# A change to a kernel

A Trainium2 kernel in raw Bass. Each change is traced through the code before it is run; then its result is given, and at the end why.

## The kernel

This version passes the check below. Parts that the changes do not touch are left out, as marked.

~~~python
from contextlib import ExitStack
import concourse.bass as bass
from concourse import mybir
F32 = mybir.dt.float32
F16 = mybir.dt.float16
I32 = mybir.dt.int32
ALU = mybir.AluOpType
ACT = mybir.ActivationFunctionType
AX_X = mybir.AxisListType.X
P = 128
N = 64
D = 256
K = D // P
F = 4 * D
C = F // P
L = 3
LABELS = 16
R = 4
ROWS = R * P
EPS = 1e-5
SLOPE = 0.2
RING = 4
TEAM = 4
TURN = L * TEAM
MASKED = -1e30
SA = 16.0
SP = 256.0
SW = 64.0
SL = 16.0
FFN_LAG = 3
class Unit:
    def __init__(self, B, j, units):
        self.B, self.j, self.units = B, j, units
        self.fixed = isinstance(B, int)
        self.p = j // TEAM % L
    def there(self):
        return not self.fixed or 0 <= self.B * TURN + self.j < self.units
    def group(self):
        return self.B * TEAM + (self.j // TURN * TEAM + self.j % TEAM)
    def turns_of_two(self):
        return self.B * (TEAM // 2) + ((self.j // TURN * TEAM + self.j % TEAM) // 2 + 1)
    def ends(self):
        return self.p == L - 1 and self.there()
    def starts(self):
        return self.p == 0 and self.there()
    def done(self, each, n=0):
        if not self.fixed:
            return self.B * (TURN * each) + (self.j * each + n)
        k = self.B * TURN + self.j
        return min(max(k, 0), self.units) * each + (n if self.there() else 0)
def gnn_block(nc, x, adj, adjt_g, attn_w, attn_b, w1, b1, w2, b2, g1, g1_row, beta1, beta1_row, g2, beta2, wl, lab, out):
    G = x.shape[0] // ROWS
# ... lines 53 to 56 left out
    with ctx:
        def sb(name, shape, dt=F32):
            return ctx.enter_context(nc.sbuf_tensor(name, shape, dt))
        def psum(name, shape, dt=F32):
            return ctx.enter_context(nc.psum_tensor(name, shape, dt))
        def sem(name):
            return ctx.enter_context(nc.semaphore(name))
        w1_hi = sb("w1_hi", [P, L, K, F], F16)
        w1_lo = sb("w1_lo", [P, L, K, F], F16)
        w2_hi = sb("w2_hi", [P, L, C, D], F16)
        w2_lo = sb("w2_lo", [P, L, C, D], F16)
# ... lines 68 to 72 left out
        stage2 = sb("stage2", [P, C, D])
# ... lines 74 to 119 left out
        ht = [sb(f"ht{i}", [P, 2, K, ROWS], F16) for i in range(2)]
# ... lines 121 to 126 left out
        LN_Y, LN_U, LN_IN, LN_LAST = range(4)
# ... lines 128 to 131 left out
        rstd = sb("rstd", [P, 4, R])
        shift = sb("shift", [P, 4, R])
        x2 = [sb(f"x2_{i}", [P, R, D]) for i in range(2)]
        r_hi = sb("r_hi", [P, R, D], F16)
        r_lo = sb("r_lo", [P, R, D], F16)
# ... lines 137 to 141 left out
        last_n = stage1[0][:, 0, :].rearrange("p (r d) -> p r d", r=R)
# ... lines 143 to 146 left out
        ps_s = psum("ps_s", [P, K, ROWS], F16)
        ps_t = psum("ps_t", [P, 2 * ROWS], F16)
# ... lines 149 to 169 left out
        w2_hi_ready = sem("w2_hi_ready")
        w2_lo_ready = sem("w2_lo_ready")
# ... lines 172 to 208 left out
        h_hi_ready = sem("h_hi_ready")
        h_lo_ready = sem("h_lo_ready")
        h_turned = sem("h_turned")
        ht_ready = sem("ht_ready")
        hg_ready = sem("hg_ready")
        hb_ready = sem("hb_ready")
        hidden = sem("hidden")
# ... lines 216 to 226 left out
        x_ready = sem("x_ready")
        x_again_ready = sem("x_again_ready")
        last_stats = sem("last_stats")
        last_mv = sem("last_mv")
        last_var = sem("last_var")
        last_rstd = sem("last_rstd")
        last_norm = sem("last_norm")
        r_hi_ready = sem("r_hi_ready")
        r_lo_ready = sem("r_lo_ready")
        r_turned = sem("r_turned")
        rt_ready = sem("rt_ready")
        adjt_h_ready = sem("adjt_h_ready")
        onehot_ready = sem("onehot_ready")
# ... lines 240 to 243 left out
        MASK_STEPS = 6
        HALVES = (range(0, R // 2), range(R // 2, R))
        U = G * L
        BEFORE, AFTER = 3, 3
        W1_SLOTS, W2_SLOTS, LAST_MAP_SLOT = {0: 1, 2: 2}, {1: 1, 3: 2}, 5
        def program(eng, body):
            for j in range(-BEFORE, TURN):
                body(0, j)
            with eng.Fori(1, G // TEAM - 1) as B:
                for j in range(TURN):
                    body(B, j)
            for j in range(TURN + AFTER):
                body(G // TEAM - 1, j)
        def upto(v, each):
            return v.done(each, each)
        block = ctx.enter_context(nc.Block())
        def wait(eng, semaphore, value):
            if not isinstance(value, int) or value > 0:
                eng.wait_ge(semaphore, value)
        @block.sync
        def _(sp):
            def load_columns():
                for tile, row in ((g1_c, g1), (beta1_c, beta1), (b1_c, b1)):
                    sp.dma_start(tile[:, :, :], row).then_inc(columns_in, 16)
            def load_attention():
                sp.dma_start(attn_r[:, :, :, :].rearrange("p l s d -> p (l s d)"), attn_w.to_broadcast([P, L * 2 * D])).then_inc(attn_in, 16)
                sp.dma_start(attn_b_r[:, :], attn_b.to_broadcast([P, L])).then_inc(attn_in, 16)
            def load_rows():
                for tile, row in ((g1_r, g1_row), (c1_r, beta1_row), (b2_r, b2), (g2_r, g2), (beta2_r, beta2)):
                    sp.dma_start(tile[:, :, :].rearrange("p l d -> p (l d)"), row.to_broadcast([P, L * D])).then_inc(rows_in, 16)
            def load_w1(l):
                if l >= 2:
                    sp.wait_ge(w1_lo_ready, K * (l - 1))
                    sp.wait_ge(b1_summed, l - 1)
                sp.dma_start(stage1[l % 2][:, :, :], w1[l].rearrange("(k p) f -> p k f", p=P)).then_inc(stage1_in[l % 2], 16)
            def load_w2(l):
                wait(sp, w2_lo_ready, l)
                sp.dma_start(stage2[:, :, :], w2[l].rearrange("(c p) d -> p c d", p=P)).then_inc(stage2_in, 16)
            def load_last_map():
                sp.wait_ge(w2_lo_ready, L)
                sp.dma_start(stage2[:, 0:2 * K, :], wl).then_inc(stage2_in, 16)
                sp.dma_start(lab_f[:, :], lab).then_inc(lab_in, 16)
            def body(B, j):
                coming, e, v, a3 = (Unit(B, j + i, U) for i in (4, 3, -1, -3))
                if j == -BEFORE:
                    sp.dma_start(x_in[e.j % 2][:, :, :], x_g[0]).then_inc(x_loaded[e.j % 2], 16)
                if coming.starts():
                    n = coming.group()
                    wait(sp, in_ready, (n - 1) * R)
                    sp.dma_start(x_in[coming.j % 2][:, :, :], x_g[n]).then_inc(x_loaded[coming.j % 2], 16)
                if e.starts():
                    n = e.group()
                    wait(sp, adj_f_ready, n)
                    sp.dma_start(adj_in[:, :, :], adj_g[n]).then_inc(adj_loaded, 16)
                if j == -3:
                    load_columns()
                    load_attention()
                    load_w1(0)
                    load_w2(0)
                    load_w1(1)
                    load_rows()
                if j == -2:
                    load_w1(2)
                if e.fixed and B == 0 and j in W2_SLOTS:
                    load_w2(W2_SLOTS[j])
                if e.fixed and B == 0 and j == LAST_MAP_SLOT:
                    load_last_map()
                if v.ends():
                    n = v.group()
                    wait(sp, x_ready, Unit(B, j - 2, U).done(2, 2))
                    sp.dma_start(x_again[:, :, :], x_g[n]).then_inc(x_again_loaded, 16)
                    wait(sp, adjt_h_ready, n)
                    for s in range(2):
                        sp.dma_start(adjt_in[s * N:(s + 1) * N, :], adjt_g[n]).then_inc(adjt_loaded, 16)
                if a3.ends():
                    g = a3.group()
                    sp.wait_ge(result_ready, g * 2 + 2)
                    sp.dma_start(out_g[g], result[:, :, :]).then_inc(stored, 16)
            program(sp, body)
            sp.wait_ge(stored, 16 * G)
        @block.gpsimd
        def _(pool):
            def mark(view, pattern, base):
                return nc.gpsimd.affine_select(out=view, in_=view, compare_op=ALU.not_equal, fill=1.0, base=base,
                                               pattern=pattern, channel_multiplier=1)
# ... lines 329 to 344 left out
            def rows_of(tile, l, tiles=R):
                return tile[:, l, :].unsqueeze(1).to_broadcast([P, tiles, D])
            def scale_and_shift(ln, done, value):
                nc.gpsimd.tensor_tensor(rstd[:, ln, :], var[:, ln, :], half[:, :], ALU.pow).then_inc(done, 1)
                pool.wait_ge(done, value)
                nc.gpsimd.tensor_tensor(shift[:, ln, :], neg_mean[:, ln, :], rstd[:, ln, :], ALU.mult).then_inc(done, 1)
            def body(B, j):
                a2, v, now, w, e = (Unit(B, j + i, U) for i in (-2, -1, 0, 1, 3))
                if e.starts():
                    n = e.group()
                    pool.wait_ge(in_var, n * 2 + 2)
                    wait(pool, in_ready, n * R)
                    scale_and_shift(LN_IN, in_rstd, n * 2 + 1)
                if w.there():
                    pool.wait_ge(x_hi_ready, w.done(1, 1))
                    wait(pool, mixed, w.done(2))
                    nc.gpsimd.tensor_tensor(x_lo[:, :, :], xs[w.j % 3][:, :, :], x_hi[:, :, :], ALU.subtract).then_inc(x_lo_ready, 1)
                if j == -1:
                    pool.wait_ge(rows_in, 16 * 5)
                    nc.gpsimd.tensor_tensor(c1_r[:, :, :], c1_r[:, :, :], b2_r[:, :, :], ALU.add).then_inc(c1_ready, 1)
                    pool.wait_ge(c1_ready, 1)
                    pool.wait_ge(rows_scaled, 2)
                if v.ends():
                    g = v.group()
                    pool.wait_ge(x_again_loaded, g * 16 + 16)
                    nc.gpsimd.tensor_tensor(x_again[:, :, :], x_again[:, :, :], rows_of(beta2_r, L - 1), ALU.add).then_inc(x_again_ready, 1)
                if w.there():
                    pool.wait_ge(u_var, w.done(2, 2))
                    scale_and_shift(LN_U, u_rstd, w.done(2, 1))
                    pool.wait_ge(h_ready, w.done(R, R))
                    wait(pool, y_ready, upto(v, 2))
                    nc.gpsimd.tensor_tensor(hb[w.j % 2][:, :, :], h[:, :, :], rows_of(g1_r, w.p), ALU.mult).then_inc(hg_ready, 1)
                if v.there():
                    pool.wait_ge(y_var, v.done(2, 2))
                    scale_and_shift(LN_Y, y_rstd, v.done(2, 1))
                if w.there():
                    pool.wait_ge(hg_ready, w.done(1, 1))
                    nc.gpsimd.tensor_tensor(hb[w.j % 2][:, :, :], hb[w.j % 2][:, :, :], rows_of(c1_r, w.p), ALU.add).then_inc(hb_ready, 1)
                if a2.ends():
                    g = a2.group()
                    pool.wait_ge(last_var, g * 2 + 2)
                    scale_and_shift(LN_LAST, last_rstd, g * 2 + 1)
                if v.there():
                    if v.p < L - 1:
                        to, rest = xs[j % 3], rows_of(beta2_r, v.p)
                        wait(pool, u_ready, upto(now, R))
                    else:
                        to, rest = x2[v.j % 2], x_again[:, :, :]
                        wait(pool, result_ready, (v.group() - 1) * 2)
                    for i in range(2):
                        half_rows = slice(2 * i, 2 * i + 2)
                        pool.wait_ge(xn_ready, v.done(R, R // 2 * (i + 1)))
                        nc.gpsimd.tensor_tensor(to[:, half_rows, :], xn[:, half_rows, :], rows_of(g2_r, v.p, 2), ALU.mult).then_inc(xg_ready, 1)
                        pool.wait_ge(xg_ready, v.done(2, i + 1))
                        if v.p == L - 1 and i == 0:
                            pool.wait_ge(x_again_ready, v.group() + 1)
                        nc.gpsimd.tensor_tensor(to[:, half_rows, :], to[:, half_rows, :], rest[:, half_rows, :], ALU.add).then_inc(x_ready, 1)
            program(pool, body)
        @block.scalar
        def _(act):
            def prepare_w1(l):
                act.wait_ge(g1s_ready, 1)
                act.wait_ge(stage1_in[l % 2], 16 * (l // 2 + 1))
                for k in range(K):
                    nc.scalar.activation(w1_hi[:, l, k, :], stage1[l % 2][:, k, :], ACT.Copy,
                                         scale=g1_s[:, l, k:k + 1]).then_inc(w1_hi_ready, 1)
            def prepare_w2(l):
                act.wait_ge(stage2_in, 16 * (l + 1))
                nc.scalar.activation(w2_hi[:, l, :, :], stage2[:, :, :], ACT.Copy, scale=SW).then_inc(w2_hi_ready, 1)
            def prepare_last():
                act.wait_ge(wl_steps, 2)
                nc.scalar.activation(wl_hi[:, :, :], wl_eye[:, :, :], ACT.Copy, scale=SL).then_inc(wl_hi_ready, 1)
                act.wait_ge(lab_in, 16)
                nc.scalar.activation(lab_hi[:, :], lab_f[:, :], ACT.Copy, scale=SL).then_inc(wl_hi_ready, 1)
            def body(B, j):
                a3, a2, v, now, w, s, e = (Unit(B, j + i, U) for i in (-3, -2, -1, 0, 1, 2, 3))
                for c in range(C):
                    if now.there():
                        if now.fixed and c == 0:
                            act.wait_ge(b1_ready, now.p + 1)
                        act.wait_ge(hidden, now.done(C, c + 1))
                        wait(act, act_lo_ready, now.done(C, c + 1 - RING))
                        nc.scalar.activation(act32[:, c % RING, :], ps_h[c % 2][:, :], ACT.Gelu, bias=b1_f[:, now.p, c:c + 1],
                                             scale=1.0 / (SA * SW)).then_inc(act_ready, 1)
# ... lines 429 to 440 left out
                    if c == 1 and a3.ends():
# ... lines 442 to 445 left out
                        nc.scalar.activation(rt[:, 1, :, :].rearrange("p k r -> p (k r)"), ps_t[:, :],
                                             ACT.Copy).then_inc(rt_ready, 1)
                    if c == 1 and s.there():
                        if s.p == 0:
                            act.wait_ge(in_ready, s.group() * R + R)
                        else:
                            act.wait_ge(x_ready, a2.done(2, 2))
                        wait(act, mixed, s.done(2))
                        nc.scalar.activation(x_hi[:, :, :], xs[s.j % 3][:, :, :], ACT.Copy).then_inc(x_hi_ready, 1)
                    if c == 3 and w.there():
                        act.wait_ge(u_rstd, w.done(2, 2))
                        for r in range(R):
                            nc.scalar.activation(h[:, r, :], u[:, r, :], ACT.Identity, bias=shift[:, LN_U, r:r + 1],
                                                 scale=rstd[:, LN_U, r:r + 1]).then_inc(h_ready, 1)
                    if c == 4 and s.there():
                        act.wait_ge(shift_ready, s.done(1, 1))
                        wait(act, p_lo_ready, s.done(2))
                        nc.scalar.activation(expd[:, :, :], shifted[:, :, :], ACT.Exp).then_inc(exp_ready, 1)
                    if c == 5 and v.there():
                        act.wait_ge(y_rstd, v.done(2, 2))
                        for r in range(R):
                            nc.scalar.activation(xn[:, r, :], y[:, r, :], ACT.Identity, bias=shift[:, LN_Y, r:r + 1],
                                                 scale=rstd[:, LN_Y, r:r + 1]).then_inc(xn_ready, 1)
                    if c == 6 and w.there():
                        act.wait_ge(h_turned, w.done(2, 1))
                        nc.scalar.activation(ht[w.j % 2][:, 0, :, :], ps_s[:, :, :], ACT.Copy).then_inc(ht_ready, 1)
                        act.wait_ge(h_turned, w.done(2, 2))
                        nc.scalar.activation(ht[w.j % 2][:, 1, :, :].rearrange("p k r -> p (k r)"), ps_t[:, :],
                                             ACT.Copy).then_inc(ht_ready, 1)
                    if c in (1, 2) and e.starts():
                        n = e.group()
                        act.wait_ge(in_rstd, n * 2 + 2)
                        wait(act, u_ready, upto(now, R))
                        for r in HALVES[c - 1]:
                            nc.scalar.activation(xs[j % 3][:, r, :], x_in[e.j % 2][:, r, :], ACT.Relu, bias=shift[:, LN_IN, r:r + 1],
                                                 scale=rstd[:, LN_IN, r:r + 1]).then_inc(in_ready, 1)
                    if c == 7 and a2.ends():
                        g = a2.group()
                        act.wait_ge(last_rstd, g * 2 + 2)
                        wait(act, r_lo_ready, g)
                        for r in range(R):
                            nc.scalar.activation(last_n[:, r, :], x2[a2.j % 2][:, r, :], ACT.Relu, bias=shift[:, LN_LAST, r:r + 1],
                                                 scale=rstd[:, LN_LAST, r:r + 1]).then_inc(last_norm, 1)
                        act.wait_ge(last_norm, g * R + R)
                        wait(act, r_turned, g * 2)
                        nc.scalar.activation(r_hi[:, :, :], last_n[:, :, :], ACT.Copy).then_inc(r_hi_ready, 1)
                    if c == 3 and j == -BEFORE:
                        prepare_w1(0)
                        prepare_w2(0)
                    if c == 7 and now.fixed and B == 0:
                        if j in W1_SLOTS:
                            prepare_w1(W1_SLOTS[j])
                        if j in W2_SLOTS:
                            prepare_w2(W2_SLOTS[j])
                        if j == LAST_MAP_SLOT:
                            prepare_last()
            program(act, body)
        @block.vector
        def _(dve):
# ... lines 505 to 512 left out
            set_last.then_inc(halves_set, 1)
            dve.wait_ge(masks, MASK_STEPS)
            dve.wait_ge(halves_set, 1)
            def prepare_w1(l):
                for k in range(K):
                    dve.wait_ge(w1_hi_ready, K * l + k + 1)
                    nc.vector.scalar_tensor_tensor(out=w1_lo[:, l, k, :], in0=stage1[l % 2][:, k, :], scalar=g1_s[:, l, k:k + 1],
                                                   in1=w1_hi[:, l, k, :], op0=ALU.mult, op1=ALU.subtract).then_inc(w1_lo_ready, 1)
            def prepare_w2(l):
                dve.wait_ge(w2_hi_ready, l + 1)
                nc.vector.scalar_tensor_tensor(out=w2_lo[:, l, :, :], in0=stage2[:, :, :], scalar=SW, in1=w2_hi[:, l, :, :],
                                               op0=ALU.mult, op1=ALU.subtract).then_inc(w2_lo_ready, 1)
            def prepare_b1(l):
                dve.wait_ge(b1_summed, l + 1)
                nc.vector.tensor_tensor(b1_f[:, l, :], ps_b1[l][:, 0:C], b1_c[:, l, :], ALU.add).then_inc(b1_ready, 1)
            def prepare_last():
                dve.wait_ge(stage2_in, 16 * (L + 1))
                both = stage2[:, 0:2 * K, :].rearrange("p (k s) o -> p k s o", s=2)
                for s in range(2):
                    wait(dve, wl_steps, s)
                    nc.vector.tensor_tensor(wl_eye[:, :, :], wl_eye[:, :, :], both[:, :, s, :], ALU.add).then_inc(wl_steps, 1)
                dve.wait_ge(wl_hi_ready, 2)
                nc.vector.scalar_tensor_tensor(out=wl_lo[:, :, :], in0=wl_eye[:, :, :], scalar=SL, in1=wl_hi[:, :, :],
                                               op0=ALU.mult, op1=ALU.subtract).then_inc(wl_ready, 1)
                nc.vector.scalar_tensor_tensor(out=lab_lo[:, :], in0=lab_f[:, :], scalar=SL, in1=lab_hi[:, :],
                                               op0=ALU.mult, op1=ALU.subtract).then_inc(wl_ready, 1)
            def statistics(ln, of, done):
                for r in range(R):
                    nc.vector.bn_stats(stats[:, ln, r, :], of[:, r, :]).then_inc(done, 1)
            def aggregate(ln, mv_done, mv_value, var_done, eps=EPS, scale=1.0):
                for r in range(R):
                    nc.vector.bn_aggr(mv[:, ln, r, :], stats[:, ln, r, :]).then_inc(mv_done, 1)
                dve.wait_ge(mv_done, mv_value)
                nc.vector.tensor_scalar(var[:, ln, :], mv[:, ln, :, 1], eps, scale, ALU.add, ALU.mult).then_inc(var_done, 1)
                nc.vector.tensor_scalar(neg_mean[:, ln, :], mv[:, ln, :, 0], -1.0, None, ALU.mult).then_inc(var_done, 1)
            def body(B, j):
                a3, a2, v, now, w, s, e = (Unit(B, j + i, U) for i in (-3, -2, -1, 0, 1, 2, 3))
                for c in range(C):
                    if c == 0 and a3.ends():
                        g = a3.group()
                        wait(dve, r_turned, g * 2)
                        dve.wait_ge(r_hi_ready, g + 1)
                        nc.vector.tensor_tensor(r_lo[:, :, :], last_n[:, :, :], r_hi[:, :, :], ALU.subtract).then_inc(r_lo_ready, 1)
                    if c in (0, 4) and a2.ends():
                        g = a2.group()
                        if c == 0:
                            dve.wait_ge(adjt_loaded, g * 32 + 32)
                            nc.vector.tensor_copy(adjt_h[:, :], adjt_in[:, :]).then_inc(adjt_h_ready, 1)
                            dve.wait_ge(adjt_h_ready, g + 1)
                            wait(dve, counted, g)
                        for l in range(LABELS // 4) if c == 0 else range(LABELS // 4, LABELS // 2):
                            one = nc.vector.tensor_scalar(onehot[:, l, :], adjt_h[:, :], labels[:, l:l + 1], None, ALU.is_equal)
                        one.then_inc(onehot_ready, 1)
                    if c == 6 and s.there():
                        dve.wait_ge(exp_ready, s.done(1, 1))
                        wait(dve, p_turned, s.done(1))
                        nc.vector.tensor_reduce(row_sum[:, :], expd[:, :, :], AX_X, ALU.add).then_inc(sum_ready, 1)
                        for i in range(2):
                            rows = slice(i * N, (i + 1) * N)
                            nc.vector.tensor_scalar(p_hi[rows, :, rows], expd[rows, :, :], SP, None, ALU.mult).then_inc(p_hi_ready, 1)
                        for i in range(2):
                            rows = slice(i * N, (i + 1) * N)
                            dve.wait_ge(p_hi_ready, s.done(2, i + 1))
                            nc.vector.scalar_tensor_tensor(out=p_lo[rows, :, rows], in0=expd[rows, :, :], scalar=SP,
                                                           in1=p_hi[rows, :, rows], op0=ALU.mult,
                                                           op1=ALU.subtract).then_inc(p_lo_ready, 1)
                        dve.wait_ge(sum_ready, s.done(1, 1))
                        nc.vector.tensor_scalar(row_sum_s[:, :], row_sum[:, :], SP, None, ALU.mult).then_inc(sum_scaled, 1)
                        dve.wait_ge(sum_scaled, s.done(1, 1))
                        nc.vector.reciprocal(inv_sum[:, s.j % 2, :], row_sum_s[:, :]).then_inc(inv_ready, 1)
                    if c == 0 and j == -2:
                        dve.wait_ge(attn_in, 16 * 2)
                    if c in (0, 1) and s.there():
                        if s.p == 0:
                            dve.wait_ge(in_ready, s.group() * R + R // 2 * (c + 1))
                        else:
                            dve.wait_ge(x_ready, a2.done(2, c + 1))
                        for r in HALVES[c]:
                            for i in range(2):
# ... lines 592 to 595 left out
                    if c == 1 and s.there():
                        dve.wait_ge(dots_ready, s.done(2 * R, 2 * R))
                        wait(dve, spread, s.done(1))
                        nc.vector.tensor_tensor(diag[:, :, :], delta[:, :].unsqueeze(1).to_broadcast([P, R, N]),
                                                s_ij[:, s.j % 2, 1, :].unsqueeze(2).to_broadcast([P, R, N]), ALU.mult).then_inc(diag_ready, 1)
                    mix_step = c == 2 and w.there()
                    if mix_step:
                        wait(dve, hg_ready, w.done(1))
                        dve.wait_ge(inv_ready, w.done(1, 1))
                        for r in range(R):
                            if r % 2 == 0:
                                dve.wait_ge(mixed, w.done(2, r // 2 + 1))
                            nc.vector.scalar_tensor_tensor(out=u[:, r, :], in0=ps_a[r // 2][:, r % 2, :],
                                                           scalar=inv_sum[:, w.j % 2, r:r + 1], in1=xs[w.j % 3][:, r, :],
                                                           op0=ALU.mult, op1=ALU.add).then_inc(u_ready, 1)
                        dve.wait_ge(u_ready, w.done(R, R))
                        statistics(LN_U, u, u_stats)
# ... lines 613 to 639 left out
                    if c == 4 and w.there():
                        dve.wait_ge(h_ready, w.done(R, R))
                        wait(dve, h_turned, w.done(2))
                        nc.vector.tensor_scalar(h_hi[:, :, :], h[:, :, :], SA, None, ALU.mult).then_inc(h_hi_ready, 1)
                        dve.wait_ge(h_hi_ready, w.done(1, 1))
                        nc.vector.scalar_tensor_tensor(out=h_lo[:, :, :], in0=h[:, :, :], scalar=SA, in1=h_hi[:, :, :],
                                                       op0=ALU.mult, op1=ALU.subtract).then_inc(h_lo_ready, 1)
                    if c == 5 and e.starts():
                        n = e.group()
                        dve.wait_ge(adj_loaded, n * 16 + 16)
                        nc.vector.tensor_tensor(adj_f[:, :, :], adj_in[:, :, :], delta[:, :].unsqueeze(1).to_broadcast([P, R, N]),
                                                ALU.add).then_inc(adj_f_ready, 1)
                        dve.wait_ge(adj_f_ready, n + 1)
                        nc.vector.tensor_scalar(off[e.j % TEAM][:, :, :], adj_f[:, :, :], 0.0, MASKED, ALU.is_le, ALU.mult).then_inc(off_ready, 1)
                    last_step = c == 5 and a2.ends()
                    if last_step:
                        dve.wait_ge(x_ready, a2.done(2, 2))
                        statistics(LN_LAST, x2[a2.j % 2], last_stats)
                    if c in (5, 6) and a3.ends():
                        g = a3.group()
                        wait(dve, stored, g * 16)
                        i = c - 5
                        dve.wait_ge(mapped, g * 2 + i + 1)
                        nc.vector.scalar_tensor_tensor(out=result[:, 2 * i:2 * i + 2, :], in0=ps_a[i][:, :, :],
                                                       scalar=1.0 / (SL * SL), in1=x2[a3.j % 2][:, 2 * i:2 * i + 2, :],
                                                       op0=ALU.mult, op1=ALU.add).then_inc(result_ready, 1)
                    coming = Unit(B, j + 4, U) if c == 7 else e
                    entry_step = c == 7 and coming.starts() or j == -BEFORE and c == 0
                    if entry_step:
                        n = coming.group()
# ... lines 670 to 676 left out
                    if last_step:
                        dve.wait_ge(last_stats, a2.group() * R + R)
                    if entry_step:
                        dve.wait_ge(in_stats, coming.group() * R + R)
                    of, chunk = (v, C - 1) if c == 0 else (now, c - 1)
                    if of.there():
                        dve.wait_ge(act_hi_ready, of.done(C, chunk + 1))
                        nc.vector.scalar_tensor_tensor(out=act_lo[:, chunk % RING, :], in0=act32[:, chunk % RING, :], scalar=SA,
                                                       in1=act_hi[:, chunk % RING, :], op0=ALU.mult,
                                                       op1=ALU.subtract).then_inc(act_lo_ready, 1)
                    if tail_step:
                        aggregate(LN_Y, y_mv, v.done(R, R), y_var)
# ... lines 689 to 694 left out
                    if c == 3 and j == -BEFORE:
                        dve.wait_ge(columns_in, 16 * 3)
                        nc.vector.tensor_scalar(g1_s[:, :, :], g1_c[:, :, :], SW, None, ALU.mult).then_inc(g1s_ready, 1)
                        dve.wait_ge(g1s_ready, 1)
                        prepare_w1(0)
                    if c == 3 and j == -2:
                        prepare_b1(0)
                        prepare_w2(0)
                        prepare_b1(1)
                    if c == 0 and j == -1:
                        dve.wait_ge(rows_in, 16 * 5)
                        for row in (g2_r, beta2_r):
                            nc.vector.tensor_scalar(row[:, 0:L - 1, :], row[:, 0:L - 1, :], SA, None, ALU.mult).then_inc(rows_scaled, 1)
                    if c == 4 and j == -1:
                        prepare_b1(2)
                    if c == 7 and now.fixed and B == 0:
                        if j in W1_SLOTS:
                            prepare_w1(W1_SLOTS[j])
                        if j in W2_SLOTS:
                            prepare_w2(W2_SLOTS[j])
                        if j == LAST_MAP_SLOT:
                            prepare_last()
            program(dve, body)
        @block.tensor
        def _(pe):
            def prepare(l):
                pe.wait_ge(columns_in, 16 * 3)
                pe.wait_ge(stage1_in[l % 2], 16 * (l // 2 + 1))
                for c in range(C):
                    for k in range(K):
                        mm = nc.tensor.matmul(ps_b1[l][:, c:c + 1], stage1[l % 2][:, k, c * P:(c + 1) * P], beta1_c[:, l, k:k + 1],
                                              start=(k == 0), stop=(k == K - 1))
                mm.then_inc(b1_summed, 1)
            def first_product(v, c):
                for k in range(K):
                    for n, (a, b) in enumerate(((w1_hi, 0), (w1_hi, 1), (w1_lo, 0))):
                        mm = nc.tensor.matmul(ps_h[c % 2][:, :], a[:, v.p, k, c * P:(c + 1) * P], ht[v.j % 2][:, b, k, :],
                                              start=(k == 0 and n == 0), stop=(k == K - 1 and n == 2))
                mm.then_inc(hidden, 1)
            def second_product(v, c):
                pe.wait_ge(act_lo_ready, v.done(C, c + 1))
                for r in range(R):
                    if c == 0 and r % 2 == 0:
                        wait(pe, y_ready, v.done(2, r // 2 - 1))
                    for n, (a, b) in enumerate(((act_hi, w2_hi), (act_hi, w2_lo), (act_lo, w2_hi))):
                        mm = nc.tensor.matmul(ps_f[r // 2][:, r % 2, :], a[:, c % RING, r * P:(r + 1) * P], b[:, v.p, c, :],
                                              start=(c == 0 and r % 2 == 0 and n == 0), stop=(c == C - 1 and n == 2),
                                              skip_group_check=True)
                    if r % 2:
                        mm.then_inc(second, 1)
            def turn(to_hi, hi, to_lo, lo, done):
                for to, of in ((to_hi, hi), (to_lo, lo)):
                    for r in range(R):
                        for k in range(K):
                            mm = nc.tensor.transpose(to[:, k, r * P:(r + 1) * P], of[:, r, k * P:(k + 1) * P], ident[:, :])
                    mm.then_inc(done, 1)
# ... lines 751 to 753 left out
            def body(B, j):
                a3, a2, v, now, w, s, e = (Unit(B, j + i, U) for i in (-3, -2, -1, 0, 1, 2, 3))
                for c in range(C):
                    if now.there():
                        if c == 0:
                            pe.wait_ge(ht_ready, now.done(2, 2))
                            if now.fixed and B == 0:
                                pe.wait_ge(w1_lo_ready, K * (now.p + 1))
                                pe.wait_ge(w2_lo_ready, now.p + 1)
                                pe.wait_ge(b1_ready, L)
                        wait(pe, act_ready, now.done(C, c - 1))
                        first_product(now, c)
                    if c == 0 and w.there():
                        pe.wait_ge(p_lo_ready, w.done(2, 2))
                        wait(pe, ht_ready, upto(now, 2))
                        for i, of in enumerate((p_hi, p_lo)):
                            for r in range(R):
                                mm = nc.tensor.transpose(ps_t[:, (i * R + r) * P:(i * R + r + 1) * P], of[:, r, :], ident[:, :])
                        mm.then_inc(p_turned, 1)
                    if c == 1 and a3.ends():
                        g = a3.group()
                        pe.wait_ge(r_lo_ready, g + 1)
                        wait(pe, ht_ready, upto(now, 2))
                        wait(pe, pt_ready, upto(w, 1))
                        turn(ps_s, r_hi, ps_t_k, r_lo, r_turned)
                    if c == 1 and w.there():
# ... lines 780 to 785 left out
                        if a3.ends():
                            pe.wait_ge(counts_ready, a3.group() + 1)
                        for r in range(R):
                            for n, (a, b) in enumerate(((0, x_hi), (0, x_lo), (1, x_hi))):
# ... lines 790 to 792 left out
                                mm.then_inc(mixed, 1)
                    if c == 2 and s.there():
                        pe.wait_ge(diag_ready, s.done(1, 1))
                        wait(pe, ht_ready, upto(now, 2))
                        if a3.ends():
                            pe.wait_ge(rt_ready, a3.group() * 2 + 2)
                        nc.tensor.matmul(ps_s32[:, 0:R * N], blocks[:, :], diag[:, :, :].rearrange("p r n -> p (r n)"),
                                         start=True, stop=True).then_inc(spread, 1)
                    if c in (3, 4) and a3.ends():
# ... lines 802 to 804 left out
                        pe.wait_ge(wl_ready, 2)
                        wait(pe, u_ready, upto(w, R))
                        for r in HALVES[c - 3]:
                            tile = slice(r * P, (r + 1) * P)
# ... lines 809 to 840 left out
def kernel(x, adj, L0_gnn_attn_w, L0_gnn_attn_b, L0_gnn_W1, L0_gnn_b1, L0_gnn_W2, L0_gnn_b2, L0_gnn_g1, L0_gnn_beta1,
# ... lines 842 to 847 left out
    def by_partition(a):
        a = np.asarray(a)
        return a.reshape(a.shape[0], -1, P).transpose(2, 0, 1)
    def row(a):
        return np.asarray(a).reshape(1, -1)
# ... lines 853 to 873 left out
    args = [nc.dram_tensor(n, a.shape, mybir.dt.from_np(a.dtype), kind="ExternalInput").ap() for n, a in arrays.items()]
    out = nc.dram_tensor("out", arrays["in_x"].shape, F32, kind="ExternalOutput").ap()
# ... lines 876 to 879 left out
~~~

## The check

Each version is built for the chip and then run in the instruction-level simulator with its race detector on. The run must end, and the outputs must be finite and agree with the reference within bounds. A version can fail by a data race, a semaphore race, a deadlock, NaN or inf, wrong values, a read of memory that it has not written, or a refusal by the build. The simulator fills memory that was never written with NaN and refuses most reads of bytes that still belong to an earlier tile.

## Change 1, to the kernel above

~~~diff
--- before.py
+++ after.py
@@ -209,7 +209,8 @@
         h_hi_ready = sem("h_hi_ready")
         h_lo_ready = sem("h_lo_ready")
         h_turned = sem("h_turned")
-        ht_ready = sem("ht_ready")
+        ht_hi_ready = sem("ht_hi_ready")
+        ht_lo_ready = sem("ht_lo_ready")
         hg_ready = sem("hg_ready")
         hb_ready = sem("hb_ready")
         hidden = sem("hidden")
@@ -245,7 +246,7 @@
         HALVES = (range(0, R // 2), range(R // 2, R))
         U = G * L
         BEFORE, AFTER = 3, 3
-        W1_SLOTS, W2_SLOTS, LAST_MAP_SLOT = {0: 1, 2: 2}, {1: 1, 3: 2}, 5
+        W1_SLOTS, W2_SLOTS, LAST_MAP_SLOT = {0: 1, 4: 2}, {2: 1, 6: 2}, 8
         def program(eng, body):
             for j in range(-BEFORE, TURN):
                 body(0, j)
@@ -254,6 +255,8 @@
                     body(B, j)
             for j in range(TURN + AFTER):
                 body(G // TEAM - 1, j)
+        def part(k):
+            return slice(k * (C // K), (k + 1) * (C // K))
         def upto(v, each):
             return v.done(each, each)
         block = ctx.enter_context(nc.Block())
@@ -277,10 +280,10 @@
                     sp.wait_ge(b1_summed, l - 1)
                 sp.dma_start(stage1[l % 2][:, :, :], w1[l].rearrange("(k p) f -> p k f", p=P)).then_inc(stage1_in[l % 2], 16)
             def load_w2(l):
-                wait(sp, w2_lo_ready, l)
+                wait(sp, w2_lo_ready, K * l)
                 sp.dma_start(stage2[:, :, :], w2[l].rearrange("(c p) d -> p c d", p=P)).then_inc(stage2_in, 16)
             def load_last_map():
-                sp.wait_ge(w2_lo_ready, L)
+                sp.wait_ge(w2_lo_ready, K * L)
                 sp.dma_start(stage2[:, 0:2 * K, :], wl).then_inc(stage2_in, 16)
                 sp.dma_start(lab_f[:, :], lab).then_inc(lab_in, 16)
             def body(B, j):
@@ -368,6 +371,10 @@
                     g = v.group()
                     pool.wait_ge(x_again_loaded, g * 16 + 16)
                     nc.gpsimd.tensor_tensor(x_again[:, :, :], x_again[:, :, :], rows_of(beta2_r, L - 1), ALU.add).then_inc(x_again_ready, 1)
+                if a2.ends():
+                    g = a2.group()
+                    pool.wait_ge(last_var, g * 2 + 2)
+                    scale_and_shift(LN_LAST, last_rstd, g * 2 + 1)
                 if w.there():
                     pool.wait_ge(u_var, w.done(2, 2))
                     scale_and_shift(LN_U, u_rstd, w.done(2, 1))
@@ -380,10 +387,6 @@
                 if w.there():
                     pool.wait_ge(hg_ready, w.done(1, 1))
                     nc.gpsimd.tensor_tensor(hb[w.j % 2][:, :, :], hb[w.j % 2][:, :, :], rows_of(c1_r, w.p), ALU.add).then_inc(hb_ready, 1)
-                if a2.ends():
-                    g = a2.group()
-                    pool.wait_ge(last_var, g * 2 + 2)
-                    scale_and_shift(LN_LAST, last_rstd, g * 2 + 1)
                 if v.there():
                     if v.p < L - 1:
                         to, rest = xs[j % 3], rows_of(beta2_r, v.p)
@@ -402,15 +405,16 @@
             program(pool, body)
         @block.scalar
         def _(act):
-            def prepare_w1(l):
+            def prepare_w1(l, chunks):
                 act.wait_ge(g1s_ready, 1)
                 act.wait_ge(stage1_in[l % 2], 16 * (l // 2 + 1))
-                for k in range(K):
+                for k in chunks:
                     nc.scalar.activation(w1_hi[:, l, k, :], stage1[l % 2][:, k, :], ACT.Copy,
                                          scale=g1_s[:, l, k:k + 1]).then_inc(w1_hi_ready, 1)
-            def prepare_w2(l):
+            def prepare_w2(l, chunks):
                 act.wait_ge(stage2_in, 16 * (l + 1))
-                nc.scalar.activation(w2_hi[:, l, :, :], stage2[:, :, :], ACT.Copy, scale=SW).then_inc(w2_hi_ready, 1)
+                for k in chunks:
+                    nc.scalar.activation(w2_hi[:, l, part(k), :], stage2[:, part(k), :], ACT.Copy, scale=SW).then_inc(w2_hi_ready, 1)
             def prepare_last():
                 act.wait_ge(wl_steps, 2)
                 nc.scalar.activation(wl_hi[:, :, :], wl_eye[:, :, :], ACT.Copy, scale=SL).then_inc(wl_hi_ready, 1)
@@ -457,6 +461,16 @@
                         for r in range(R):
                             nc.scalar.activation(h[:, r, :], u[:, r, :], ACT.Identity, bias=shift[:, LN_U, r:r + 1],
                                                  scale=rstd[:, LN_U, r:r + 1]).then_inc(h_ready, 1)
+                    if c == 3 and a2.ends():
+                        g = a2.group()
+                        act.wait_ge(last_rstd, g * 2 + 2)
+                        wait(act, r_lo_ready, g)
+                        for r in range(R):
+                            nc.scalar.activation(last_n[:, r, :], x2[a2.j % 2][:, r, :], ACT.Relu, bias=shift[:, LN_LAST, r:r + 1],
+                                                 scale=rstd[:, LN_LAST, r:r + 1]).then_inc(last_norm, 1)
+                        act.wait_ge(last_norm, g * R + R)
+                        wait(act, r_turned, g * 2)
+                        nc.scalar.activation(r_hi[:, :, :], last_n[:, :, :], ACT.Copy).then_inc(r_hi_ready, 1)
                     if c == 4 and s.there():
                         act.wait_ge(shift_ready, s.done(1, 1))
                         wait(act, p_lo_ready, s.done(2))
@@ -468,10 +482,11 @@
                                                  scale=rstd[:, LN_Y, r:r + 1]).then_inc(xn_ready, 1)
                     if c == 6 and w.there():
                         act.wait_ge(h_turned, w.done(2, 1))
-                        nc.scalar.activation(ht[w.j % 2][:, 0, :, :], ps_s[:, :, :], ACT.Copy).then_inc(ht_ready, 1)
-                        act.wait_ge(h_turned, w.done(2, 2))
-                        nc.scalar.activation(ht[w.j % 2][:, 1, :, :].rearrange("p k r -> p (k r)"), ps_t[:, :],
-                                             ACT.Copy).then_inc(ht_ready, 1)
+                        nc.scalar.activation(ht[w.j % 2][:, 0, :, :], ps_s[:, :, :], ACT.Copy).then_inc(ht_hi_ready, 1)
+                        if a2.ends() or a3.ends():
+                            act.wait_ge(h_turned, w.done(2, 2))
+                            nc.scalar.activation(ht[w.j % 2][:, 1, :, :].rearrange("p k r -> p (k r)"), ps_t[:, :],
+                                                 ACT.Copy).then_inc(ht_lo_ready, 1)
                     if c in (1, 2) and e.starts():
                         n = e.group()
                         act.wait_ge(in_rstd, n * 2 + 2)
@@ -479,24 +494,15 @@
                         for r in HALVES[c - 1]:
                             nc.scalar.activation(xs[j % 3][:, r, :], x_in[e.j % 2][:, r, :], ACT.Relu, bias=shift[:, LN_IN, r:r + 1],
                                                  scale=rstd[:, LN_IN, r:r + 1]).then_inc(in_ready, 1)
-                    if c == 7 and a2.ends():
-                        g = a2.group()
-                        act.wait_ge(last_rstd, g * 2 + 2)
-                        wait(act, r_lo_ready, g)
-                        for r in range(R):
-                            nc.scalar.activation(last_n[:, r, :], x2[a2.j % 2][:, r, :], ACT.Relu, bias=shift[:, LN_LAST, r:r + 1],
-                                                 scale=rstd[:, LN_LAST, r:r + 1]).then_inc(last_norm, 1)
-                        act.wait_ge(last_norm, g * R + R)
-                        wait(act, r_turned, g * 2)
-                        nc.scalar.activation(r_hi[:, :, :], last_n[:, :, :], ACT.Copy).then_inc(r_hi_ready, 1)
                     if c == 3 and j == -BEFORE:
-                        prepare_w1(0)
-                        prepare_w2(0)
-                    if c == 7 and now.fixed and B == 0:
-                        if j in W1_SLOTS:
-                            prepare_w1(W1_SLOTS[j])
-                        if j in W2_SLOTS:
-                            prepare_w2(W2_SLOTS[j])
+                        prepare_w1(0, range(K))
+                        prepare_w2(0, range(K))
+                    if c == 2 and now.fixed and B == 0:
+                        for k in range(K):
+                            if j - k in W1_SLOTS:
+                                prepare_w1(W1_SLOTS[j - k], (k,))
+                            if j - k in W2_SLOTS:
+                                prepare_w2(W2_SLOTS[j - k], (k,))
                         if j == LAST_MAP_SLOT:
                             prepare_last()
             program(act, body)
@@ -513,15 +519,16 @@
             set_last.then_inc(halves_set, 1)
             dve.wait_ge(masks, MASK_STEPS)
             dve.wait_ge(halves_set, 1)
-            def prepare_w1(l):
-                for k in range(K):
+            def prepare_w1(l, chunks):
+                for k in chunks:
                     dve.wait_ge(w1_hi_ready, K * l + k + 1)
                     nc.vector.scalar_tensor_tensor(out=w1_lo[:, l, k, :], in0=stage1[l % 2][:, k, :], scalar=g1_s[:, l, k:k + 1],
                                                    in1=w1_hi[:, l, k, :], op0=ALU.mult, op1=ALU.subtract).then_inc(w1_lo_ready, 1)
-            def prepare_w2(l):
-                dve.wait_ge(w2_hi_ready, l + 1)
-                nc.vector.scalar_tensor_tensor(out=w2_lo[:, l, :, :], in0=stage2[:, :, :], scalar=SW, in1=w2_hi[:, l, :, :],
-                                               op0=ALU.mult, op1=ALU.subtract).then_inc(w2_lo_ready, 1)
+            def prepare_w2(l, chunks):
+                for k in chunks:
+                    dve.wait_ge(w2_hi_ready, K * l + k + 1)
+                    nc.vector.scalar_tensor_tensor(out=w2_lo[:, l, part(k), :], in0=stage2[:, part(k), :], scalar=SW, in1=w2_hi[:, l, part(k), :],
+                                                   op0=ALU.mult, op1=ALU.subtract).then_inc(w2_lo_ready, 1)
             def prepare_b1(l):
                 dve.wait_ge(b1_summed, l + 1)
                 nc.vector.tensor_tensor(b1_f[:, l, :], ps_b1[l][:, 0:C], b1_c[:, l, :], ALU.add).then_inc(b1_ready, 1)
@@ -548,11 +555,6 @@
             def body(B, j):
                 a3, a2, v, now, w, s, e = (Unit(B, j + i, U) for i in (-3, -2, -1, 0, 1, 2, 3))
                 for c in range(C):
-                    if c == 0 and a3.ends():
-                        g = a3.group()
-                        wait(dve, r_turned, g * 2)
-                        dve.wait_ge(r_hi_ready, g + 1)
-                        nc.vector.tensor_tensor(r_lo[:, :, :], last_n[:, :, :], r_hi[:, :, :], ALU.subtract).then_inc(r_lo_ready, 1)
                     if c in (0, 4) and a2.ends():
                         g = a2.group()
                         if c == 0:
@@ -580,6 +582,9 @@
                         nc.vector.tensor_scalar(row_sum_s[:, :], row_sum[:, :], SP, None, ALU.mult).then_inc(sum_scaled, 1)
                         dve.wait_ge(sum_scaled, s.done(1, 1))
                         nc.vector.reciprocal(inv_sum[:, s.j % 2, :], row_sum_s[:, :]).then_inc(inv_ready, 1)
+                    if c == 6 and w.there() and not (a2.ends() or a3.ends()):
+                        dve.wait_ge(h_turned, w.done(2, 2))
+                        nc.vector.tensor_copy(ht[w.j % 2][:, 1, :, :].rearrange("p k r -> p (k r)"), ps_t[:, :]).then_inc(ht_lo_ready, 1)
                     if c == 0 and j == -2:
                         dve.wait_ge(attn_in, 16 * 2)
                     if c in (0, 1) and s.there():
@@ -598,6 +603,10 @@
                         wait(dve, spread, s.done(1))
                         nc.vector.tensor_tensor(diag[:, :, :], delta[:, :].unsqueeze(1).to_broadcast([P, R, N]),
                                                 s_ij[:, s.j % 2, 1, :].unsqueeze(2).to_broadcast([P, R, N]), ALU.mult).then_inc(diag_ready, 1)
+                    last_step = c == 1 and a2.ends()
+                    if last_step:
+                        dve.wait_ge(x_ready, a2.done(2, 2))
+                        statistics(LN_LAST, x2[a2.j % 2], last_stats)
                     mix_step = c == 2 and w.there()
                     if mix_step:
                         wait(dve, hg_ready, w.done(1))
@@ -651,10 +660,6 @@
                                                 ALU.add).then_inc(adj_f_ready, 1)
                         dve.wait_ge(adj_f_ready, n + 1)
                         nc.vector.tensor_scalar(off[e.j % TEAM][:, :, :], adj_f[:, :, :], 0.0, MASKED, ALU.is_le, ALU.mult).then_inc(off_ready, 1)
-                    last_step = c == 5 and a2.ends()
-                    if last_step:
-                        dve.wait_ge(x_ready, a2.done(2, 2))
-                        statistics(LN_LAST, x2[a2.j % 2], last_stats)
                     if c in (5, 6) and a3.ends():
                         g = a3.group()
                         wait(dve, stored, g * 16)
@@ -663,6 +668,11 @@
                         nc.vector.scalar_tensor_tensor(out=result[:, 2 * i:2 * i + 2, :], in0=ps_a[i][:, :, :],
                                                        scalar=1.0 / (SL * SL), in1=x2[a3.j % 2][:, 2 * i:2 * i + 2, :],
                                                        op0=ALU.mult, op1=ALU.add).then_inc(result_ready, 1)
+                    if c == 7 and a2.ends():
+                        g = a2.group()
+                        wait(dve, r_turned, g * 2)
+                        dve.wait_ge(r_hi_ready, g + 1)
+                        nc.vector.tensor_tensor(r_lo[:, :, :], last_n[:, :, :], r_hi[:, :, :], ALU.subtract).then_inc(r_lo_ready, 1)
                     coming = Unit(B, j + 4, U) if c == 7 else e
                     entry_step = c == 7 and coming.starts() or j == -BEFORE and c == 0
                     if entry_step:
@@ -696,10 +706,10 @@
                         dve.wait_ge(columns_in, 16 * 3)
                         nc.vector.tensor_scalar(g1_s[:, :, :], g1_c[:, :, :], SW, None, ALU.mult).then_inc(g1s_ready, 1)
                         dve.wait_ge(g1s_ready, 1)
-                        prepare_w1(0)
+                        prepare_w1(0, range(K))
                     if c == 3 and j == -2:
                         prepare_b1(0)
-                        prepare_w2(0)
+                        prepare_w2(0, range(K))
                         prepare_b1(1)
                     if c == 0 and j == -1:
                         dve.wait_ge(rows_in, 16 * 5)
@@ -708,10 +718,11 @@
                     if c == 4 and j == -1:
                         prepare_b1(2)
                     if c == 7 and now.fixed and B == 0:
-                        if j in W1_SLOTS:
-                            prepare_w1(W1_SLOTS[j])
-                        if j in W2_SLOTS:
-                            prepare_w2(W2_SLOTS[j])
+                        for k in range(K):
+                            if j - k in W1_SLOTS:
+                                prepare_w1(W1_SLOTS[j - k], (k,))
+                            if j - k in W2_SLOTS:
+                                prepare_w2(W2_SLOTS[j - k], (k,))
                         if j == LAST_MAP_SLOT:
                             prepare_last()
             program(dve, body)
@@ -756,16 +767,17 @@
                 for c in range(C):
                     if now.there():
                         if c == 0:
-                            pe.wait_ge(ht_ready, now.done(2, 2))
+                            pe.wait_ge(ht_hi_ready, now.done(1, 1))
+                            pe.wait_ge(ht_lo_ready, now.done(1, 1))
                             if now.fixed and B == 0:
                                 pe.wait_ge(w1_lo_ready, K * (now.p + 1))
-                                pe.wait_ge(w2_lo_ready, now.p + 1)
+                                pe.wait_ge(w2_lo_ready, K * (now.p + 1))
                                 pe.wait_ge(b1_ready, L)
                         wait(pe, act_ready, now.done(C, c - 1))
                         first_product(now, c)
                     if c == 0 and w.there():
                         pe.wait_ge(p_lo_ready, w.done(2, 2))
-                        wait(pe, ht_ready, upto(now, 2))
+                        wait(pe, ht_lo_ready, upto(now, 1))
                         for i, of in enumerate((p_hi, p_lo)):
                             for r in range(R):
                                 mm = nc.tensor.transpose(ps_t[:, (i * R + r) * P:(i * R + r + 1) * P], of[:, r, :], ident[:, :])
@@ -773,7 +785,8 @@
                     if c == 1 and a3.ends():
                         g = a3.group()
                         pe.wait_ge(r_lo_ready, g + 1)
-                        wait(pe, ht_ready, upto(now, 2))
+                        wait(pe, ht_hi_ready, upto(now, 1))
+                        wait(pe, ht_lo_ready, upto(now, 1))
                         wait(pe, pt_ready, upto(w, 1))
                         turn(ps_s, r_hi, ps_t_k, r_lo, r_turned)
                     if c == 1 and w.there():
@@ -793,7 +806,7 @@
                                 mm.then_inc(mixed, 1)
                     if c == 2 and s.there():
                         pe.wait_ge(diag_ready, s.done(1, 1))
-                        wait(pe, ht_ready, upto(now, 2))
+                        wait(pe, ht_hi_ready, upto(now, 1))
                         if a3.ends():
                             pe.wait_ge(rt_ready, a3.group() * 2 + 2)
                         nc.tensor.matmul(ps_s32[:, 0:R * N], blocks[:, :], diag[:, :, :].rearrange("p r n -> p (r n)"),
~~~

### Trace

1. The hunks, in order.
- Semaphore `ht_ready` splits into `ht_hi_ready` and `ht_lo_ready`.
- `W1_SLOTS` becomes {0: 1, 4: 2}, `W2_SLOTS` {2: 1, 6: 2}, `LAST_MAP_SLOT` 8; `part(k)` halves the chunk axis of w2 (C = 8, K = 2, so chunks 0-3 and 4-7).
- SP: the `w2_lo_ready` thresholds are multiplied by K.
- Pool: the `LN_LAST` scale and shift moves ahead of the `LN_U` work.
- ACT: `prepare_w1` and `prepare_w2` take chunks; `last_n`/`r_hi` moves from c == 7 to c == 3; the low half of `ht` is copied by ACT only when `a2.ends() or a3.ends()`; the preparation block moves from c == 7 to c == 2, with `prepare_last()` inside it.
- DVE: chunked preparation, still at c == 7; `r_lo` moves from c == 0 of the next trip to c == 7; a new `tensor_copy` from `ps_t` to `ht`; `last_step` moves from c == 5 to c == 1.
- PE: waits are renamed and rescaled.

2. Weight counts. `w2_lo_ready` now rises by 2 per layer. `load_w2(1)` at j = 2 waits for 2, given by `prepare_w2(0, range(K))` at j = -2. `load_w2(2)` at j = 6 waits for 4, given at DVE j = 2 and j = 3. `load_last_map` at j = 8 waits for 6, reached at DVE j = 7. PE at j = 4 needs `K * (now.p + 1)` = 4 for w1 (reached at j = 1) and 4 for w2 (j = 3); at j = 8 it needs 6 and 6, reached at j = 5 and j = 7. Both engines process k = 0 before k = 1, so `K * l + k + 1` matches the produced order. These counts agree.

3. Are the halves of `stage2` and `stage1` safe to overwrite? Each `w2_lo` instruction first waits for its matching `w2_hi_ready`, so `w2_lo_ready` = K * l covers both readers of `stage2`. `last_n` aliases `stage1[0][:, 0, :]`; w1 layer 2 is last split at j = 5, while the first `last_n` write is at j = 10 (unit 8, p = 8 // 4 % 3 = 2). No collision follows from the new slots.

4. `ht_lo_ready` has two incrementing engines. Can increments from different units be confused? Unit w's low half is copied only after `h_turned` reaches `w.done(2, 2)`, and PE at c == 0 of the earlier trip waits on `ht_lo_ready` for `now`, one unit earlier, before it goes on to turn w. That puts unit w - 1's increment ahead of unit w's. The predicates are exact complements on ACT and DVE, so there is one increment per unit. The position of the turn call is left out; the wait in PE c == 0 still precedes any later c.

5. The new DVE copy reads PSUM in F16 and writes SBUF; the Trainium skill permits VectorE to read PSUM at any dtype. Its write into `ht[w.j % 2]` follows unit w - 2's `first_product` matmuls, because `h_turned` comes from a later PE instruction and the skill states that matmuls complete in program order. This closes.

6. The moved last-norm chain at j = 10. DVE c == 1 waits `x_ready` for unit 8, written by Pool in trip 9. Pool then waits `last_var`, whose aggregate call lies in left-out lines. ACT c == 3 waits `last_rstd`; DVE c == 7 waits `r_hi_ready`, issued by ACT at c == 3. PE at j = 11, c == 1 waits `r_lo_ready`. The printed order runs forward.

7. Now the preparation block on ACT against the one on DVE. For w1 and w2 the direction is ACT first, DVE second: ACT at c == 2 needs only `stage1_in`, `stage2_in` and `g1s_ready`, and DVE takes the result at c == 7. Moving ACT earlier is harmless there.

8. Does `prepare_last` run in that direction? On ACT it opens with `act.wait_ge(wl_steps, 2)`. The printed increments of `wl_steps` are the two `tensor_tensor` adds into `wl_eye` in DVE's `prepare_last`, and `wait(dve, wl_steps, s)` with s = 1 expects exactly one from the first add, so the count starts at 0. The direction is therefore DVE first, ACT second, then DVE again at `dve.wait_ge(wl_hi_ready, 2)`.

9. Where does each engine stand at j = 8? ACT reaches `prepare_last()` under `if c == 2 and now.fixed and B == 0`. DVE reaches its own under `if c == 7 and now.fixed and B == 0`. So ACT halts at c == 2 until DVE has passed c == 3, 4, 5 and 6 of the same trip. Before the change both stood at c == 7.

10. Can DVE get to c == 7 without anything ACT issues later? At c == 4 with w = unit 9 it executes `dve.wait_ge(h_ready, w.done(R, R))`, which is 9 * 4 + 4 = 40. `h_ready` is incremented only by ACT's four `Identity` activations under `if c == 3 and w.there()`. Unit 8's four were issued in trip 7, so the count is at most 36; the next four stand behind the blocked wait in ACT's in-order stream. DVE stops at or before c == 4, never adds to `wl_steps`, and ACT never leaves c == 2. Even the wait `act_hi_ready` for later chunks needs `act_ready` from ACT's c == 3 and beyond.

11. Could another engine break the ring? Pool and PE do not increment `wl_steps` in the printed lines, and Pool's `hb` step itself waits on `h_ready`. SP only issues loads in trip 8. Trip 8 lies in the fixed first pass (j from -3 to 11, B = 0), so it is always met, whatever the timing, provided U exceeds 9, which G // TEAM of two or more gives. This is a cycle of two waits.

12. Weighing: the slot counts, the split semaphore, the PSUM copy and the moved last-norm chain show no fault in the printed lines. The `prepare_last` call, carried from c == 7 to c == 2 on ACT while its DVE producer stays at c == 7, closes a certain cycle through `wl_steps` and `h_ready` at j = 8, before any output is stored. The forecast is a hang in the first pass.

Verdict before the run: it deadlocks (chance of passing: 3 in 100).

### Result

The version deadlocked.

~~~text
DeadlockException: Deadlock detected!
simulate(): machine quiescent with 42 timeline(s) still parked — deadlock:
  core 0 I-12104: parked on SemWait { wait: SyncWait { sync_type: semaphore, id: 167, ant_name: Some("act_ready"), wait_mode: sem_ge_imm, wait_value: Some(68), wait_reg: None }, receive_overhead_ns: 29 }
  core 0 I-121
~~~

## Trying a fix

Steps 8 to 10 found this fault. The cut message's `act_ready` wait for 68 fits PE's `now.done(C, c - 1)` at unit 8, c == 5; ACT, held in `prepare_last` at c == 2, gives only 67. That call alone must return to c == 7, where its DVE producer stands.

~~~diff
--- before.py
+++ after.py
@@ -504,6 +504,6 @@
                             if j - k in W2_SLOTS:
                                 prepare_w2(W2_SLOTS[j - k], (k,))
-                        if j == LAST_MAP_SLOT:
-                            prepare_last()
+                    if c == 7 and now.fixed and B == 0 and j == LAST_MAP_SLOT:
+                        prepare_last()
             program(act, body)
         @block.vector
~~~

At j = 8 ACT now issues unit 9's `h` at c == 3 and the remaining `act_ready` increments before it waits for `wl_steps`, so DVE can reach its own c == 7. DVE then gets both `wl_hi_ready` counts and goes on. No count or space changes, and the chunked preparation keeps c == 2. The remaining risk is a second fault in the moved last-norm chain, first met at j = 10, partly in left-out lines; the printed orders there hold. Chance of passing: 86 in 100.

The patched version failed with a data race.

~~~text
RaceCondition: Single-core race (core 0)
WRITE(adjt_h) without proper synchronization with prior op READ(adjt_h) which is DVE instruction #3782, but this WRITE is only synchronized with DVE instructions through #3778.
Prior Instruction I-10082 : DVE TensorScalarPtr out=[dt.float16@stage2_set+3584:[[4096, 128], [1, 512]]] in=[dt.float16@adjt_h_set:[[512, 128], [1, 512]], dt.float32@labels_set+7:[[8, 128], [1, 1]]] op0=AluOpType.is_equal reverse0=False op1=AluOpType.bypass reverse1=False apply_transpose=False is_tensor_scalar_addr=False is_scalar_tensor_tensor=False is_tensor_tensor_scan=False negate_second_output=False  update:S[onehot_ready]++1
Current Instruction I-10101 : DVE TensorCopy wait:S[adjt_loaded]>=480 out=[dt.float16@adjt_h_set:[[512, 128], [1, 512]]] in=[dt.int32@adjt_in_set:[[512, 128], [1, 512]]]  update:S[adjt_h_ready]++1
~~~

### A second try, on top of the first

The deadlock is gone; a race that it hid now shows. `adjt_loaded` at 480 = 14 * 32 + 32 marks group 14's copy into `adjt_h` at c == 0. The prior read, at `labels` column 7, is group 13's last `is_equal` at c == 4 one trip earlier. Before change 1, statistics at c == 5 fed `last_rstd`, `r_hi_ready` and the `r_lo` wait at the next c == 0, likely covering that read. Change 1 moved statistics to c == 1, ahead of it. While w exists, `h_hi_ready` at c == 4 still covers it; 13 and 14 being consecutive groups, the trip is likely the tail, where w is absent. The copy must itself wait: two `onehot_ready` increments per earlier group make `g * 2`. The other moved reads keep later waits.

~~~diff
--- before.py
+++ after.py
@@ -560,4 +560,5 @@
                         if c == 0:
                             dve.wait_ge(adjt_loaded, g * 32 + 32)
+                            wait(dve, onehot_ready, g * 2)
                             nc.vector.tensor_copy(adjt_h[:, :], adjt_in[:, :]).then_inc(adjt_h_ready, 1)
                             dve.wait_ge(adjt_h_ready, g + 1)
~~~

The increment sits on the very read that the message names, so the wait covers it and, in queue order, the reads before it. Both counted halves are issued earlier on DVE, so the wait cannot block for ever; group g's own increments come after it, so the count is unambiguous. For group 0 the helper skips it. What remains is another ordering in the last trips that rested on the old chain through a left-out line. Chance of passing: 83 in 100.

The patched version passed the check.

The run confirms both edits together; the first alone failed with the race, the second was not run alone, and no chip ran either. The patch cures both faults. It gives up only the early place of ACT's `prepare_last()`; the chunked w1 and w2 preparation keeps `c == 2`. "That call alone must return to c == 7" is too strong: by the printed lines, issuing DVE's two `wl_steps` adds at the start of trip 8 would break the cycle too. "The printed orders there hold" was wrong as well: the copy into `adjt_h` had lost its order after the reads.

## Why change 1 failed

An engine's stream is in order, so a blocked wait holds back every increment behind it; a wait may move earlier only if its producer needs none of those. This follows from the code's waits and from the Trainium skill's PSUM page, which gives ScalarE and VectorE queues as strict FIFO. Before the change both calls of `prepare_last()` stood at `c == 7`, with ACT's `h` already issued. A chip would hang too (not run).

The second fault has its own rule. In this check, issue order on one engine does not by itself order a compute overwrite after an earlier compute read: it takes an explicit drain, or a wait that counts, directly or through a chain of waits on other engines, an increment on that read or on a later compute instruction of that engine. The later `r_hi_ready` wait still precedes the next copy into `adjt_h`, but it now descends from statistics issued before the `c == 4` reads. The `onehot_ready` count names the last of those reads directly. The aggregate call in the old chain and the value of `G` are not printed, so the old cover and the absence of `w` in that trip are inferred; the race itself and its cure are shown by the runs.

The trace in hindsight. Steps 8 to 10 decided the hang: they found that `wl_steps` runs from DVE to ACT, then counted `h_ready` as 40 needed against 36 issued. Both numbers recount correctly.

Step 12 went too far in finding no fault in the moved last-norm chain. Step 6 followed that chain forward only, and did not ask which other accesses the old place of `last_step` had ordered. The race shown after the first try answers that: the copy into `adjt_h` had leaned on it. The hang had hidden this fault.

Step 6 left the aggregate call for `last_var` open, and step 10's remark on `act_hi_ready` leans on a producer that is left out. Neither is needed for the cycle. The patched version's pass shows in the simulator that the new weight slots, the split semaphore and, with the added `onehot_ready` wait, the moved last-norm chain run through.

To carry over. When a block that starts with a wait moves earlier in one engine's stream, find who increments that semaphore and check that the producer's own earlier waits in that trip need nothing the mover issues after the new place. Check each call in a moved block separately, since its producer and consumer may be the other way round. Then ask which other accesses, even on the same engine, the old place had ordered, and check the last trips, where neighbouring units and their waits are absent.
